# A change to a kernel

A Trainium2 kernel in raw Bass. Each change is traced through the code before it is run; then its result is given, and at the end why.

## The inputs

From the reference program:

~~~python
kernel_name = 'mk_conv_preact_d4_conv_nchw64_r2_ab813c'
~~~

The reference program's inputs, by name, type and shape:

~~~text
x: float32 [16, 32, 32, 32]
L0_conv_codebooks: float32 [8, 512, 32]
L1_conv_w_hidden: float32 [192, 32]
L1_conv_b_hidden: float32 [192]
L1_conv_w_dw: float32 [192, 3, 3]
L1_conv_b_dw: float32 [192]
L1_conv_w_proj: float32 [32, 64]
L1_conv_b_proj: float32 [32]
L1_conv_ln_w: float32 [64]
L1_conv_ln_b: float32 [64]
L2_conv_w_ud: float32 [32, 32, 9]
L2_conv_b_ud: float32 [32]
L2_conv_w_du: float32 [32, 32, 9]
L2_conv_b_du: float32 [32]
L2_conv_w_lr: float32 [32, 32, 9]
L2_conv_b_lr: float32 [32]
L2_conv_w_rl: float32 [32, 32, 9]
L2_conv_b_rl: float32 [32]
L3_conv_w_off: float32 [18, 32, 3, 3]
L3_conv_b_off: float32 [18]
L3_conv_g_gn_off: float32 [18]
L3_conv_b_gn_off: float32 [18]
L3_conv_w_dsc: float32 [32, 32, 9, 1]
L3_conv_b_dsc: float32 [32]
L3_conv_g_gn: float32 [32]
L3_conv_b_gn: float32 [32]
~~~

## The kernel

This version passes the check below. Parts that the changes do not touch are left out, as marked.

~~~python
from contextlib import ExitStack
import concourse.bass as bass
from concourse import mybir
F32 = mybir.dt.float32
BF16 = mybir.dt.bfloat16
F16 = mybir.dt.float16
U32 = mybir.dt.uint32
ALU = mybir.AluOpType
ACT = mybir.ActivationFunctionType
AX_X = mybir.AxisListType.X
P = 128
B, C, H, W = 16, 32, 32, 32
G = P // C
J = B // G
HW = H * W
BANK = 512
EPS = 1e-5
START = 1
NC, K = 8, 512
HALF = HW // 2
# ... lines 21 to 46 left out
def block_l0(nc, ps, X, io, const, w1):
    ident16, iota, eps = const["ident16"], const["iota"], const["eps"]
    minus_iota, one, block_ones = const["minus_iota"], const["one"], const["block_ones"]
    with ExitStack() as ctx:
        def t(name, shape, dt=F32):
            return ctx.enter_context(nc.sbuf_tensor("l0_" + name, shape, dt))
        semaphores = []
        def sem(name):
            semaphores.append(ctx.enter_context(nc.semaphore("l0_" + name)))
            return semaphores[-1]
# ... lines 57 to 60 left out
        rstd = t("rstd", [P, J])
# ... lines 62 to 133 left out
        def periods(eng, period, drain):
# ... lines 135 to 187 left out
        def _(pe):
# ... lines 189 to 237 left out
            def period(w, i, scoring, par, use):
# ... lines 239 to 241 left out
                for k in range(SLOTS):
                    if scoring:
                        scores(w, i, par, k)
                    if k == 0 and mid:
# ... lines 246 to 251 left out
                        if vi == 0:
                            pe.wait_ge(s_pick_slot[vp], START + (16 if use is None else (use + (1 - vp)) * 16))
# ... lines 254 to 286 left out
        def _(act):
# ... lines 288 to 302 left out
            def deviation(n, js):
                act.wait_ge(s_gn[n], START + 3 * len(js))
                nc.scalar.activation(std[:, js.start:js.stop], mv[:, js.start:js.stop, 1], ACT.Sqrt,
                                     bias=eps[:]).then_inc(s_std, 1)
            deviation(0, range(1))
            def distance(v, i, n):
                g = FARS["act"][n]
                nc.scalar.activation(away[:, n, :], ib16[:, i % 2, g, :], ACT.Abs,
                                     bias=minus_iota[:, 1:2]).then_inc(s_away, 1)
            def far(v, i, n):
                act.wait_ge(s_away, START + v * len(FARS["act"]) + (n + 1))
                nc.scalar.activation(onehot[:, i % 2, FARS["act"][n], 1, :], away[:, n, :], ACT.Relu,
                                     bias=one[:], scale=-1.0).then_inc(s_far["act"], 1)
            def period(w, i, scoring, par, use):
                early, fresh, mid, late = (back(w, i, par, n) for n in (1, 2, 3, 4))
                for k in range(SLOTS):
# ... lines 319 to 340 left out
                    if k == 5 and late:
# ... lines 342 to 345 left out
                        nc.scalar.activation(signed[:], ps[:, PICK, :], ACT.Sign,
                                             bias=const["minus_tiny"][:]).then_inc(s_sign, 1)
# ... lines 348 to 355 left out
        def _(pool):
            pool.wait_ge(s_cb, START + 16)
            nc.gpsimd.tensor_tensor(cb_left[:, :, 0], cb[:, :, 1], cb[:, :, 0], ALU.subtract).then_inc(s_cbp, 1)
            nc.gpsimd.tensor_tensor(cb_left[:, :, 1], cb[:, :, 0], cb[:, :, 1], ALU.add).then_inc(s_cbp, 1)
            pool.wait_ge(s_cbp, START + 2)
            nc.gpsimd.tensor_scalar(cb[:, :, 0], cb_left[:, :, 0], 0.5, None, ALU.mult).then_inc(s_cbp, 1)
            nc.gpsimd.tensor_scalar(cb[:, :, 1], cb_left[:, :, 1], -0.5, None, ALU.mult).then_inc(s_cbp, 1)
            count = 4
            left, other = cb, cb_left
            for a in range(PARTS):
# ... lines 366 to 369 left out
                if a + 1 < PARTS:
                    for kind in range(2):
                        pool.wait_ge(s_cbp, START + count)
                        nc.gpsimd.tensor_tensor(other[:, :, kind], left[:, :, kind], cbp[:, :, kind, a],
                                                ALU.subtract).then_inc(s_cbp, 1)
# ... lines 375 to 377 left out
            for i in range(UNITS):
                pool.wait_ge(s_res, START + i + 1)
                xi = X[:, i * HALF:(i + 1) * HALF]
                nc.gpsimd.tensor_tensor(xi, xi, res[:, i, :], ALU.add).then_inc(s_kept, 1)
            pool.wait_ge(s_ct, START + 16 * G)
            nc.gpsimd.tensor_tensor(ct[:, :, PAIRED:], ct[:, :, PAIRED:], ct[:, :, :PAIRED],
                                    ALU.subtract).then_inc(s_diff, 1)
# ... lines 385 to 389 left out
            def period(w, i, scoring, par, use):
                early, fresh, mid, done = (back(w, i, par, n) for n in (1, 2, 3, 5))
                if done:
# ... lines 393 to 395 left out
                    nc.gpsimd.tensor_tensor(signed[:], signed[:], step[:, vi % KEPT, :],
                                            ALU.mult).then_inc(s_signed, 1)
                if fresh:
                    near(fresh[0], fresh[1], 2)
                if done:
# ... lines 401 to 403 left out
                    nc.gpsimd.tensor_tensor(res[:, vi, :], res[:, vi, :], signed[:],
                                            ALU.subtract).then_inc(s_res, 1)
# ... lines 406 to 417 left out
                if mid:
# ... lines 419 to 421 left out
                    nc.gpsimd.tensor_tensor(product[:, vi % 2, :], res[:, vi, :], step[:, vi % KEPT, :],
                                            ALU.mult).then_inc(s_product, 1)
# ... lines 424 to 427 left out
        def _(dve):
            dve.wait_ge(s_ct0, START + 16 * G)
            nc.vector.tensor_tensor(ct_slot[:, 0, PAIRED:], ct_slot[:, 0, PAIRED:], ct_slot[:, 0, :PAIRED],
                                    ALU.subtract).then_inc(s_diff0, 1)
            dve.wait_ge(s_square, START + 1)
            nc.vector.tensor_tensor(squares[:, :, PAIRED:], squares[:, :, PAIRED:], squares[:, :, :PAIRED],
                                    ALU.subtract).then_inc(s_square, 1)
            def measure(n, j):
                dve.wait_ge(s_x[j], START + 16 * G)
                for h in range(2):
                    at = j * HW + h * HALF
                    nc.vector.bn_stats(stats[:, j, h, :], X[:, at:at + HALF]).then_inc(s_gn[n], 1)
# ... lines 440 to 443 left out
            def invert(n, js):
                dve.wait_ge(s_std, START + n + 1)
                nc.vector.reciprocal(rstd[:, js.start:js.stop], std[:, js.start:js.stop]).then_inc(s_gn[n], 1)
                dve.wait_ge(s_gn[n], START + 3 * len(js) + 1)
            def normalise(j):
                for h in range(2):
                    at = j * HW + h * HALF
                    nc.vector.tensor_scalar(res[:, 2 * j + h, :], X[:, at:at + HALF], mv[:, j, 0:1],
                                            rstd[:, j:j + 1], ALU.subtract, ALU.mult).then_inc(s_res, 1)
# ... lines 453 to 463 left out
            first, rest = range(1), range(1, J)
# ... lines 465 to 470 left out
            nc.vector.scalar_tensor_tensor(out=csq_left[:], in0=csq[:], scalar=const["part_mask"][:, 0:1],
                                           in1=ps[:, 0, :], op0=ALU.mult, op1=ALU.add).then_inc(s_csq, 1)
# ... lines 473 to 477 left out
            nc.vector.scalar_tensor_tensor(out=csq_left[:], in0=csq[:], scalar=const["part_mask"][:, 1:2],
                                           in1=csq_left[:], op0=ALU.mult, op1=ALU.add).then_inc(s_csq, 1)
# ... lines 480 to 518 left out
            def settle(v, i):
                dve.wait_ge(s_sign, START + v + 1)
                nc.vector.tensor_tensor(signed[:], signed[:], step[:, i % KEPT, :], ALU.mult).then_inc(s_signed, 1)
                dve.wait_ge(s_signed, START + v + 1)
                nc.vector.tensor_tensor(res[:, i, :], res[:, i, :], signed[:], ALU.subtract).then_inc(s_res, 1)
            def leave(i):
                dve.wait_ge(s_res, START + ALL + i + 1)
                xi = X[:, i * HALF:(i + 1) * HALF]
                nc.vector.tensor_tensor(xi, xi, res[:, i, :], ALU.subtract).then_inc(s_out, 1)
            def drain(w, i, scoring, par, use):
                if scoring:
                    return period(w, i, scoring, par, use)
                early, fresh, mid, done = (back(w, i, par, n) for n in (1, 2, 3, 5))
# ... lines 532 to 546 left out
                if mid:
# ... lines 548 to 553 left out
                    nc.vector.tensor_tensor(product[:, vi % 2, :], res[:, vi, :], step[:, vi % KEPT, :],
                                            ALU.mult).then_inc(s_product, 1)
# ... lines 556 to 560 left out
PAIRS = H // PATCH
# ... lines 562 to 572 left out
def block_l1(nc, ps, X, io, const, w1):
    ident, eps = const["ident"], const["eps"]
    with ExitStack() as ctx:
        def t(name, shape, dt=F32):
            return ctx.enter_context(nc.sbuf_tensor("l1_" + name, shape, dt))
        semaphores = []
        def sem(name):
            semaphores.append(ctx.enter_context(nc.semaphore("l1_" + name)))
            return semaphores[-1]
# ... lines 582 to 584 left out
        rstd = t("rstd", [P, J])
        xpad = t("xpad", [P, J, H + 2, PADW])
        xt = t("xt", [P, 3, 3, HW])
        xi = t("xi", [P, 2, G, HW])
# ... lines 589 to 611 left out
        s_xi = [sem(f"xi{g}") for g in range(G)]
        s_conv = sem("conv")
# ... lines 614 to 623 left out
        s_yt = sem("yt")
# ... lines 625 to 632 left out
        def lay_tap(copy, n, j):
            kx, ky = divmod(n, 3)
# ... lines 635 to 640 left out
        def _(sp):
            def inside(g):
                for u in range(2):
                    sp.dma_start(xr[PIX * u + C:PIX * u + REST, g, :], io["l1_inside"][u]).then_inc(s_xi[g], 16)
            def tap(g, n):
                kx, ky = divmod(n, 3)
                rows = slice(C * g, C * g + C)
                if n < 8:
                    sp.dma_start(xi[C * (n % 4):C * (n % 4) + C, n // 4, g, :],
                                 xt[rows, kx, ky, :]).then_inc(s_xi[g], 16)
                else:
                    halves = xt[rows, kx, ky, :].rearrange("p (a u t) -> p u a t", u=2, t=P)
                    for u in range(2):
                        sp.dma_start(xr[PIX * u:PIX * u + C, g, :].rearrange("p (a t) -> p a t", t=P),
                                     halves[:, u]).then_inc(s_xi[g], 16)
# ... lines 656 to 671 left out
            for g in range(G):
                sp.wait_ge(s_xi[g], START + INSIDE_LOADS + TAP_LOADS * J)
        @block.tensor
        def _(pe):
            pe.wait_ge(s_wc, START + 1)
            def conv(g, j, pair):
                if pair == 0:
                    pe.wait_ge(s_xi[g], START + INSIDE_LOADS + (j + 1) * TAP_LOADS)
                done = (j * G + g) * PAIRS + 2 * pair
                for py in (2 * pair, 2 * pair + 1):
                    pe.wait_ge(s_qkv, START + done - 1 + py % 2 if done else START)
                    for n in range(2):
                        for u in range(2):
                            at = P * (2 * py + u)
                            pe.matmul(ps[:, CONV_BANKS[py % 2] + u, 0:HID], xi[:, n, g, at:at + P], wc[:, n, :],
                                      start=(n == 0), stop=False)
                for py in (2 * pair, 2 * pair + 1):
                    for u in range(2):
                        rows = slice(PIX * u, PIX * u + REST)
                        mm = pe.matmul(ps[:, CONV_BANKS[py % 2] + u, 0:HID], xr[rows, g, P * py:P * (py + 1)],
                                       wc[rows, 2, :], start=False, stop=True)
                    mm.then_inc(s_conv, 1)
            def dft(g, j, first):
                pe.wait_ge(s_qkv, START + j * (G * PAIRS) + (g + 1) * PAIRS)
# ... lines 696 to 705 stand in the diff
                                  qkv[rows, g, :, at:at + QC], start=True, stop=True).then_inc(s_dft, 1)
            def inverse(g, j):
                pe.wait_ge(s_prod, START + j * (2 * G) + (2 * g + 2))
# ... lines 709 to 720 left out
            def project(j):
                pe.wait_ge(s_yt, START + (j + 1) * G)
                for g in range(G):
                    for u in range(2):
                        rows = slice(QC * u, QC * (u + 1))
# ... lines 726 to 728 left out
            for pair in range(2):
                conv(0, 0, pair)
            for j in range(J):
                for g in range(G):
                    ahead = (g + 1, j) if g + 1 < G else (0, j + 1) if j + 1 < J else None
                    behind = (g - 1, j) if g else (G - 1, j - 1) if j else None
                    dft(g, j, j == 0)
                    if ahead is not None:
                        conv(*ahead, 0)
# ... lines 738 to 747 stand in the diff
        def _(act):
            for i, js in enumerate((range(1), range(1, J))):
                act.wait_ge(s_gn[i], START + 3 * len(js))
                nc.scalar.activation(std[:, js.start:js.stop], mv[:, js.start:js.stop, 1], ACT.Sqrt,
                                     bias=eps[:]).then_inc(s_std, 1)
# ... lines 753 to 758 left out
            def copy_qkv(g, j, pairs):
                for py in pairs:
                    act.wait_ge(s_conv, START + j * (G * PAIRS) + (g * PAIRS + py + 1))
                    act.wait_ge(s_pool, START + j * (3 * G) + 3 * (g + 1))
                    at = CONV_BANKS[py % 2]
                    nc.scalar.copy(qkv[:, g, 2 * py:2 * py + 2, :], ps[:, at:at + 2, 0:HID]).then_inc(s_qkv, 1)
            def copy_yt(g, j):
                act.wait_ge(s_tr, START + j * G + (g + 1))
                act.wait_ge(s_proj, START + j)
                nc.scalar.copy(yt[:, g, :], ps[:, 5, :]).then_inc(s_yt, 1)
            def add_bias(j):
                act.wait_ge(s_proj, START + j + 1)
                act.wait_ge(s_out, START + j * PAIRS)
                for u in range(2):
                    nc.scalar.activation(biased[:, u, :], ps[:, OUT_BANK + u, :], ACT.Identity,
                                         bias=bp[:]).then_inc(s_biased, 1)
            copy_qkv(0, 0, (0, 1, 2, 3))
            for j in range(J):
                for g in range(G):
                    ahead = (g + 1, j) if g + 1 < G else (0, j + 1) if j + 1 < J else None
                    behind = (g - 1, j) if g else (G - 1, j - 1) if j else None
                    for h in range(2):
                        act.wait_ge(s_dft, START + j * (4 * G) + (4 * g + h + 1))
                        act.wait_ge(s_prod, START + j * (2 * G) + (max(0, 2 * g - 1 + h) if g else 0))
                        nc.scalar.copy(qf[:, h, :], ps[0:PRODS, 2 + 2 * h, :]).then_inc(s_qf, 1)
                    if ahead is not None:
# ... lines 785 to 799 stand in the diff
                                act.wait_ge(s_xi[i], START + INSIDE_LOADS + (j + 1) * TAP_LOADS)
                        for n in range(3 * g, min(3 * g + 3, ACT_TAPS)):
                            lay_tap(nc.scalar.copy, n, j + 1).then_inc(s_xta, 1)
            copy_yt(G - 1, J - 1)
            add_bias(J - 1)
        @block.gpsimd
        def _(pool):
            for edge in (0, H + 1):
                nc.gpsimd.memset(xpad[:, :, edge, :], 0.0).then_inc(s_border, 1)
            for edge in (0, W + 1):
                nc.gpsimd.memset(xpad[:, :, 1:H + 1, edge:edge + 1], 0.0).then_inc(s_border, 1)
            pool.sem_inc(s_pool, 3 * G)
            for j in range(J):
                for g in range(G):
                    v = qkv[:, g, :, 2 * QC:3 * QC]
                    pool.wait_ge(s_ln, START + j * (G * LN_STEPS) + (g * LN_STEPS + 3))
                    nc.gpsimd.tensor_tensor(sq[:], cen[:], cen[:], ALU.mult).then_inc(s_pool, 1)
                    pool.wait_ge(s_ln, START + j * (G * LN_STEPS) + (g * LN_STEPS + 6))
                    nc.gpsimd.tensor_tensor(y[1][:], y[0][:], lnw[:, None, :].to_broadcast([P, TOKT, QC]),
                                            ALU.mult).then_inc(s_pool, 1)
                    pool.wait_ge(s_ln, START + j * (G * LN_STEPS) + (g * LN_STEPS + 7))
                    pool.wait_ge(s_tr, START + j * G + g)
                    nc.gpsimd.tensor_tensor(y[3][:], y[2][:], v, ALU.mult).then_inc(s_pool, 1)
        @block.vector
        def _(dve):
            for i, js in enumerate((range(1), range(1, J))):
                for j in js:
                    for h in range(2):
                        at = j * HW + h * HALF
                        nc.vector.bn_stats(stats[:, j, h, :], X[:, at:at + HALF]).then_inc(s_gn[i], 1)
# ... lines 830 to 833 left out
                nc.vector.reciprocal(rstd[:, js.start:js.stop], std[:, js.start:js.stop]).then_inc(s_gn[i], 1)
                dve.wait_ge(s_gn[i], START + 3 * len(js) + 1)
                for j in js:
                    nc.vector.tensor_scalar(xpad[:, j, 1:H + 1, 1:W + 1],
                                            X[:, j * HW:(j + 1) * HW].rearrange("p (y x) -> p y x", x=W),
                                            mv[:, j, 0:1], rstd[:, j:j + 1], ALU.subtract,
                                            ALU.mult).then_inc(s_xn, 1)
                if i == 0:
# ... lines 842 to 845 left out
                    nc.vector.tensor_tensor(wc[:], wd[:], wh[:],
                                            ALU.mult).then_inc(s_wc, 1)
# ... lines 848 to 856 left out
            for j in range(J):
                for g in range(G):
                    for h in range(2):
                        dve.wait_ge(s_dft, START + j * (4 * G) + (4 * g + h + 3))
                        dve.wait_ge(s_qf, START + j * (2 * G) + (2 * g + h + 1))
                        nc.vector.tensor_tensor(prod[:, h, :], qf[:, h, :], ps[0:PRODS, 3 + 2 * h, :],
                                                ALU.mult).then_inc(s_prod, 1)
# ... lines 864 to 868 left out
                    nc.vector.tensor_scalar(mean[:], msum[:], 1.0 / QC, None, ALU.mult).then_inc(s_ln, 1)
                    dve.wait_ge(s_ln, START + j * (G * LN_STEPS) + (base + 2))
                    nc.vector.tensor_tensor(cen[:], patches, mean[:, :, None].to_broadcast([P, TOKT, QC]),
                                            ALU.subtract).then_inc(s_ln, 1)
                    dve.wait_ge(s_pool, START + j * (3 * G) + (3 * G) + (3 * g + 1))
                    nc.vector.tensor_reduce(vsum[:], sq[:], AX_X, ALU.add).then_inc(s_ln, 1)
                    if j + 1 < J and g < 2:
                        for i in range(G):
                            dve.wait_ge(s_xi[i], START + INSIDE_LOADS + (j + 1) * TAP_LOADS)
# ... lines 878 to 882 left out
                    nc.vector.tensor_tensor(y[0][:], cen[:], prstd[:, :, None].to_broadcast([P, TOKT, QC]),
                                            ALU.mult).then_inc(s_ln, 1)
# ... lines 885 to 892 left out
MARGIN = TAPS // 2
BLK = W // G
ROW = BLK + 2
# ... lines 896 to 908 stand in the diff
    xz, xi, xstats, xmv, xstd, xrstd = (ahead[name] for name in ("xz", "xi", "xstats", "xmv", "std", "rstd"))
    with ExitStack() as ctx:
        def t(name, shape, dt=F32):
            return ctx.enter_context(nc.sbuf_tensor("l2_" + name, shape, dt))
        def sem(name):
            return ctx.enter_context(nc.semaphore("l2_" + name))
# ... lines 915 to 917 left out
        rstd = t("rstd", [P, J])
        xn = t("xn", [P, J, HW])
        rows = t("rows", [P, H, B, ROW])
        columns = t("columns", [P, W, B, ROW])
        wt = t("wt", [P, DIRS, len(SHIFTS), P])
        bias = t("bias", [P, DIRS])
# ... lines 924 to 937 left out
        s_next_xz = sem("next_xz")
        def line(d, n, shift=0):
            seq = rows if d < 2 else columns
            return seq[:, n, :, 1 + shift:1 + shift + BLK]
# ... lines 942 to 948 left out
        def bank(turn, n, half):
            z = ps[:, 2 * n + half, :]
            if turn == 0:
                b = J * n + 2 * half
                return z.rearrange("p (j y x) -> p j y x", j=2, y=H), \
                    rows[:, :, b:b + 2, 1:1 + BLK].rearrange("p y j x -> p j y x")
            first = 4 * BLK // 2 * half + n
            return z.rearrange("p (x b y) -> p x b y", x=BLK // 2, b=B), \
                columns[:, first:first + 4 * (BLK // 2 - 1) + 1:4, :, 1:1 + BLK]
        def leave(copy, e, turn, half, wait):
            wait(s_turned, START + 2 * turn + half + 1)
            for n in ((0, 1) if e == "dve" else (2, 3)):
                src, dst = bank(turn, n, half)
                copy(dst, src).then_inc(s_left[e], 1)
        block = ctx.enter_context(nc.Block())
        @block.sync
        def _(sp):
            sp.dma_start(wt[:], io["l2_w"]).then_inc(s_in, 16)
            sp.dma_start(bias[:], io["l2_b"]).then_inc(s_in, 16)
            for name in L3_WEIGHTS:
                sp.dma_start(w3[name][:], io[name]).then_inc(s_later, 16)
            sp.wait_ge(s_in, START + 32)
# ... lines 971 to 977 stand in the diff
                for edge in (0, ROW - 1):
                    nc.gpsimd.memset(seq[:, :, :, edge:edge + 1], 0.0).then_inc(s_border, 1)
            pool.wait_ge(s_turned, START + 2)
            nc.gpsimd.memset(xz[:], 0.0).then_inc(s_zero, 1)
            pool.wait_ge(s_zero, START + 1)
        @block.tensor
        def _(pe):
            def part(n):
                return slice(C * n, C * n + C)
            def move(dst, n, q, moving):
                return pe.matmul(ps[part(q), dst, :], ident[part(n), part(n)], moving, start=True, stop=True)
# ... lines 989 to 998 left out
            def step(d, i, parity, n):
                outs = [slice(m, m + P // 2) for m in (0, P // 2)]
# ... lines 1001 to 1005 left out
                for k, shift in enumerate(SHIFTS):
                    for u in range(2):
                        mm = pe.matmul(z[u], wt[:, d, k, outs[u]], line(d, previous(d, i), shift), start=False,
# ... lines 1009 to 1031 left out
        def _(act):
            for half in range(2):
                act.wait_ge(s_gn[half], START + 6)
                nc.scalar.activation(std[:, 2 * half:2 * half + 2], mv[:, 2 * half:2 * half + 2, 1], ACT.Sqrt,
                                     bias=eps[:]).then_inc(s_std, 1)
            act.wait_ge(s_border, START + 4)
            for turn in range(2):
                for half in range(2):
# ... lines 1040 to 1045 stand in the diff
            for half in range(2):
                js = range(2 * half, 2 * half + 2)
                for j in js:
                    for h in range(2):
                        at = j * HW + h * HALF
                        nc.vector.bn_stats(stats[:, j, h, :], X[:, at:at + HALF]).then_inc(s_gn[half], 1)
# ... lines 1052 to 1055 left out
                nc.vector.reciprocal(rstd[:, js.start:js.stop], std[:, js.start:js.stop]).then_inc(s_gn[half], 1)
                dve.wait_ge(s_gn[half], START + 7)
                for j in js:
                    nc.vector.tensor_scalar(xn[:, j, :], X[:, j * HW:(j + 1) * HW], mv[:, j, 0:1], rstd[:, j:j + 1],
                                            ALU.subtract, ALU.mult).then_inc(s_xn, 1)
# ... lines 1061 to 1063 left out
            def step(d, i, parity, n):
# ... lines 1065 to 1067 left out
                nc.vector.scalar_tensor_tensor(out=row, in0=z, scalar=bias[:, d:d + 1], in1=row,
# ... lines 1069 to 1079 left out
            def add_output(half, r):
                dve.wait_ge(s_turned, START + 4 + half + 1)
                xj = X[:, HW * 2 * half:HW * (2 * half + 2)].rearrange("p (j y r x) -> p r j y x", j=2, r=G, x=W)
                z = ps[:, 2 * r + half, :].rearrange("p (j y x) -> p j y x", j=2, x=W)
# ... lines 1084 to 1087 left out
            for h in range(2):
                nc.vector.bn_stats(xstats[:, 0, h, :], X[:, h * HALF:(h + 1) * HALF]).then_inc(s_next, 1)
            dve.wait_ge(s_next, START + 2)
            nc.vector.bn_aggr(xmv[:, 0, :], xstats[:, 0]).then_inc(s_next, 1)
# ... lines 1092 to 1096 left out
            nc.vector.tensor_scalar(xz[:, 0, 1:H + 1, 1:W + 1], X[:, 0:HW].rearrange("p (y x) -> p y x", x=W),
                                    xmv[:, 0, 0:1], xrstd[:, 0:1], ALU.subtract, ALU.mult).then_inc(s_next_xz, 1)
# ... lines 1099 to 1101 left out
SNAKE = 9
MID = SNAKE // 2
EPITCH = W + 2 * MID
CUT = EPITCH // 2
OFFC = SNAKE + 1
POINTS = [k for d in range(1, MID + 1) for k in (MID - d, MID + d)]
# ... lines 1108 to 1112 left out
ROWS = H // 2
TERMS, SUMS, RAMPS, CUMS = 6, 6, 3, 2
SIDE, CUM, RAMP, ACC = 0, 1, 3, 6
PARTIALS = 2 * C
FIRST_OF = [next(n for n, it in enumerate(ITEMS) if it[0] == k) for k in POINTS]
LAST_OF = [max(n for n, it in enumerate(ITEMS) if it[0] == k) for k in POINTS]
RAMP_OF = {}
for _n, (_k, _m) in enumerate(ITEMS):
    for _e in range(2):
        if _m:
            RAMP_OF[2 * _n + _e] = len(RAMP_OF)
NR = len(RAMP_OF)
# ... lines 1125 to 1130 stand in the diff
    START = 0
    eps = const["eps"]
    xz, xi, xstats, xmv, std, rstd = (ahead[name] for name in ("xz", "xi", "xstats", "xmv", "std", "rstd"))
    with ExitStack() as ctx:
        def t(name, shape, dt=F32):
            return ctx.enter_context(nc.sbuf_tensor("l3_" + name, shape, dt))
        def sem(name):
            return ctx.enter_context(nc.semaphore("l3_" + name))
        xe = t("xe", [P, J, EPITCH, EPITCH])
# ... lines 1140 to 1142 left out
        raw = t("raw", [P, 2, HW])
        stats = t("stats", [P, 2, 2, 6])
        mv = t("mv", [P, 2, 2])
# ... lines 1146 to 1151 stand in the diff
        y = t("y", [P, HW])
        term = t("term", [P, TERMS, HALF])
# ... lines 1154 to 1159 stand in the diff
        s_edge = sem("edge")
        s_down = sem("down")
        s_bend = sem("bend")
        s_conv = sem("conv")
# ... lines 1164 to 1183 left out
        GS = 9
        def grid(ap):
            return ap.rearrange("p (y x) -> p y x", x=W)
# ... lines 1187 to 1196 stand in the diff
                    sp.dma_start(out[J * g + j].rearrange("c h w -> c (h w)"),
                                 X[C * g:C * g + C, HW * j:HW * (j + 1)]).then_inc(s_store, 16)
            sp.wait_ge(s_store, START + 16 * G * J)
        @block.tensor
        def _(pe):
            def group_average(norm, j, a):
                pe.wait_ge(s_gs[norm], START + j * GS + (3 if a == 0 else 6))
                pe.matmul(ps[:, SIDE, a:a + 1], avg[:, norm, :],
                          mv[:, norm, 0:1] if a == 0 else gstat[:, norm, 1:2],
# ... lines 1206 to 1213 stand in the diff
                        mm = pe.matmul(grid(ps[C * g:C * g + C, bank, :]), w_off[:, ky, :], rows[:, :, 0:W],
                                       start=(ky == 0), stop=(ky == 2), skip_group_check=True)
                if kys[-1] == 2:
# ... lines 1217 to 1231 left out
            def accumulate(operands, first, last):
                for q, (k, values) in enumerate(operands):
                    for r in range(2):
                        rows = slice(PARTIALS * r, PARTIALS * (r + 1))
                        mm = pe.matmul(grid(ps[PARTIALS * q:PARTIALS * (q + 1), ACC + r, :]), w_dsc[rows, k, rows],
                                       values(rows), start=first, stop=last, skip_group_check=True)
                return mm
            def terms(p, i):
# ... lines 1240 to 1242 left out
                operands = [(ITEMS[n][0], lambda rows, b=(p * NI + n) % SUMS: grid(isum[rows, b, :]))
                            for n in (2 * i, 2 * i + 1)]
                accumulate(operands, i == 0, i == NI // 2 - 1).then_inc(s_used, 1)
            def own_rows(p, o):
                j, h = divmod(p, 2)
                at = MID + ROWS * h
                accumulate([(k, lambda rows, k=k: xe[rows, j, at:at + ROWS, k:k + W]) for k in OWN[o]], False, False)
# ... lines 1250 to 1318 left out
            pe.wait_ge(s_raw[1], START + PASSES - 1)
            join(PASSES - 1)
            for a in range(2):
# ... lines 1322 to 1327 stand in the diff
            def copy_raw(norm, j, h):
                if norm == 0:
                    act.wait_ge(s_conv, START + j * 2 + (h + 1))
# ... lines 1331 to 1337 left out
                nc.scalar.activation(raw[:, norm, HALF * h:HALF * (h + 1)], ps[:, bank, :], ACT.Identity,
                                     bias=cols[:, 3 * norm:3 * norm + 1]).then_inc(s_raw[norm], 1)
            def group_std(norm, j):
                act.wait_ge(s_gavg[norm], START + j * 2 + 2)
                nc.scalar.activation(gstat[:, norm, 2:3], ps[:, SIDE, 1:2], ACT.Sqrt,
                                     bias=eps[:]).then_inc(s_gstd[norm], 1)
            def offsets(j):
                act.wait_ge(s_gs[0], START + j * GS + GS)
                act.wait_ge(s_off, START + j + 1)
                nc.scalar.activation(off[:], raw[:, 0, :], ACT.Tanh, bias=gstat[:, 0, 5:6],
                                     scale=gstat[:, 0, 4:5]).then_inc(s_rounded, 1)
# ... lines 1349 to 1358 left out
            def output(j):
# ... lines 1360 to 1362 left out
                nc.scalar.activation(y[:], raw[:, 1, :], ACT.Relu, bias=gstat[:, 1, 5:6],
                                     scale=gstat[:, 1, 4:5]).then_inc(s_y, 1)
# ... lines 1365 to 1374 left out
            halves = [slice(HALF * h, HALF * (h + 1)) for h in range(2)]
            for at in halves:
                nc.scalar.activation(off[:, at], raw[:, 0, at], ACT.Tanh, bias=gstat[:, 0, 5:6],
                                     scale=gstat[:, 0, 4:5]).then_inc(s_first_rounded, 1)
            for h, at in enumerate(halves):
                act.wait_ge(s_first_rounded, START + h + 1)
                nc.scalar.copy(rounded[:, at], off[:, at]).then_inc(s_first_rounded, 1)
            for h, at in enumerate(halves):
                act.wait_ge(s_first_left, START + h + 1)
                nc.scalar.copy(rounded[:, at], left[:, at]).then_inc(s_first_rounded, 1)
# ... lines 1385 to 1393 stand in the diff
                        act.wait_ge(s_term, START + p * NT + 2 * FIRST_OF[c] + 2)
                        for e, sign in enumerate((1.0, -1.0)):
                            q = p * NR + RAMP_OF[2 * n + e]
# ... lines 1397 to 1399 left out
                            nc.scalar.activation(ps[:, RAMP + q % RAMPS, :], ps[:, CUM + (p * NP + c) % CUMS, :],
                                                 ACT.Relu, bias=minus[:, m:m + 1], scale=sign).then_inc(s_ramp, 1)
# ... lines 1402 to 1432 left out
        def _(pool):
            a, b = MID, MID + W
            def extend(j):
                image = xe[:, j]
                edges = [(image[:, a:b, 0:a], image[:, a:b, a:a + 1].to_broadcast([P, H, MID])),
                         (image[:, a:b, b:], image[:, a:b, b - 1:b].to_broadcast([P, H, MID])),
                         (image[:, 0:a, :], image[:, a:a + 1, :].to_broadcast([P, MID, EPITCH])),
                         (image[:, b:, :], image[:, b - 1:b, :].to_broadcast([P, MID, EPITCH]))]
                pool.wait_ge(s_xe, START + j + 1)
                for i, (dst, src) in enumerate(edges):
                    if i == 2:
                        pool.wait_ge(s_edge, START + j * 4 + 2)
                    nc.gpsimd.tensor_copy(dst, src).then_inc(s_edge, 1)
            def slope(j, half):
                pool.wait_ge(s_edge, START + j * 4 + 4)
                at = slice(0, CUT + 1) if half == 0 else slice(CUT + 1, EPITCH - 1)
                nc.gpsimd.tensor_tensor(down[:, j % 2, at], xe[:, j, at.start + 1:at.stop + 1, :], xe[:, j, at, :],
                                        ALU.subtract).then_inc(s_down, 1)
            def bow(j, half):
                pool.wait_ge(s_down, START + j * 2 + half + 1)
                at = slice(0, CUT) if half == 0 else slice(CUT, EPITCH - 2)
                nc.gpsimd.tensor_tensor(bend[:, j % 2, at], down[:, j % 2, at.start + 1:at.stop + 1, :],
                                        down[:, j % 2, at, :], ALU.subtract).then_inc(s_bend, 1)
            def add_output(j, half):
                pool.wait_ge(s_y, START + j + 1)
# ... lines 1458 to 1470 stand in the diff
                    pool.wait_ge(s_term, START + p * NT + (2 * n + 2))
                    it = p * NI + n
                    if it >= SUMS:
                        pool.wait_ge(s_used, START + (it - SUMS) // 2 + 1)
                    t0 = (p * NT + 2 * n) % TERMS
# ... lines 1476 to 1481 stand in the diff
                            bow(j + 1, n // 6)
                    if h == 0 and j >= 2 and n in (6, 12):
                        add_output(j - 2, n // 6 - 1)
            for half in range(2):
# ... lines 1486 to 1495 stand in the diff
                    nc.vector.bn_stats(xstats[:, j, h, :], X[:, at:at + HALF]).then_inc(s_gn, 1)
            dve.wait_ge(s_gn, START + 2 * (J - 1))
            for j in range(1, J):
                nc.vector.bn_aggr(xmv[:, j, :], xstats[:, j]).then_inc(s_gn, 1)
# ... lines 1500 to 1508 stand in the diff
                if h == 1:
                    dve.wait_ge(s_gs[norm], START + j * GS + 2)
                    nc.vector.bn_aggr(mv[:, norm, :], stats[:, norm]).then_inc(s_gs[norm], 1)
            def spread_of(norm, j):
                g = gstat[:, norm, :]
                dve.wait_ge(s_gavg[norm], START + j * 2 + 1)
                nc.vector.tensor_scalar(g[:, 7:8], ps[:, SIDE, 0:1], -1.0, None, ALU.mult).then_inc(s_gs[norm], 1)
# ... lines 1516 to 1518 left out
                nc.vector.tensor_scalar(g[:, 1:2], g[:, 0:1], g[:, 0:1], mv[:, norm, 1:2],
                                        ALU.mult, ALU.add).then_inc(s_gs[norm], 1)
            def gain_of(norm, j):
# ... lines 1522 to 1525 left out
                nc.vector.tensor_scalar(g[:, 4:5], g[:, 3:4], cols[:, 3 * norm + 1:3 * norm + 2], None,
                                        ALU.mult).then_inc(s_gs[norm], 1)
                dve.wait_ge(s_gs[norm], START + j * GS + 8)
                nc.vector.tensor_scalar(g[:, 5:6], g[:, 4:5], g[:, 7:8], cols[:, 3 * norm + 2:3 * norm + 3],
                                        ALU.mult, ALU.add).then_inc(s_gs[norm], 1)
            def first_left(j):
                dve.wait_ge(s_rounded, START + 3 * j - 1)
                nc.vector.scalar_tensor_tensor(out=left[:], in0=rounded[:], scalar=part_mask[:, 0:1], in1=off[:],
                                               op0=ALU.mult, op1=ALU.add).then_inc(s_left, 1)
            def second_left(j):
                dve.wait_ge(s_rounded, START + 3 * j)
                nc.vector.scalar_tensor_tensor(out=off[:], in0=rounded[:], scalar=part_mask[:, 1:2], in1=left[:],
                                               op0=ALU.mult, op1=ALU.add).then_inc(s_left, 1)
# ... lines 1539 to 1542 left out
            halves = [slice(HALF * h, HALF * (h + 1)) for h in range(2)]
            for a, (src, dst) in enumerate(((off, left), (left, off))):
                for h, at in enumerate(halves):
                    dve.wait_ge(s_first_rounded, START + 2 * a + h + 3)
                    nc.vector.scalar_tensor_tensor(out=dst[:, at], in0=rounded[:, at], scalar=part_mask[:, a:a + 1],
                                                   in1=src[:, at], op0=ALU.mult, op1=ALU.add).then_inc(s_first_left, 1)
            for p in range(PASSES):
                j, h = divmod(p, 2)
                for n, (k, m) in enumerate(ITEMS):
# ... lines 1552 to 1556 left out
                    for e in range(2):
# ... lines 1558 to 1564 left out
                        dst = grid(term[:, q % TERMS, :])
                        if m == 0:
                            at = MID - e + ROWS * h
                            nc.vector.scalar_tensor_tensor(
                                out=dst, in0=grid(ps[:, CUM + (p * NP + c) % CUMS, :]), scalar=0.0,
                                in1=down[:, j % 2, at:at + ROWS, k:k + W], op0=ALU.min if e else ALU.max,
                                op1=ALU.mult).then_inc(s_term, 1)
                        else:
                            at = MID + (-m if e else m) - 1 + ROWS * h
                            nc.vector.scalar_tensor_tensor(
                                out=dst, in0=grid(ps[:, RAMP + (p * NR + RAMP_OF[2 * n + e]) % RAMPS, :]), scalar=1.0,
                                in1=bend[:, j % 2, at:at + ROWS, k:k + W], op0=ALU.mult,
                                op1=ALU.mult).then_inc(s_term, 1)
# ... lines 1578 to 1631 left out
def lay_out(inputs, np):
# ... lines 1633 to 1680 left out
        for k, shift in enumerate(SHIFTS):
# ... lines 1682 to 1708 left out
    for c, k in enumerate(POINTS):
        for i in range(k, MID) if k < MID else range(MID + 1, k + 1):
# ... lines 1711 to 1713 left out
    at = np.arange(P)
# ... lines 1715 to 1718 left out
    a["l3_minus"] = np.tile(-np.arange(MID, dtype=f)[None], (P, 1))
    return {n: np.ascontiguousarray(v) for n, v in a.items()}
def build_program(nc, io, out):
    with ExitStack() as ctx:
        def t(name, shape, dt=F32):
            return ctx.enter_context(nc.sbuf_tensor(name, shape, dt))
        X = t("X", [P, J * HW])
        ps = ctx.enter_context(nc.psum_tensor("ps", [P, 8, BANK], F32))
        const = {name: t("c_" + name, list(io[name].shape), io[name].dtype) for name in CONSTS}
        with ExitStack() as early:
            w1 = {name: early.enter_context(nc.sbuf_tensor("w_" + name, list(io[name].shape), F32))
                  for name in L1_WEIGHTS}
            block_l0(nc, ps, X, io, const, w1)
            block_l1(nc, ps, X, io, const, w1)
        w3 = {name: t("w_" + name, list(io[name].shape), F32) for name in L3_WEIGHTS}
# ... lines 1734 to 1740 stand in the diff
    import numpy as np
    import concourse.bacc as bacc
    from concourse.bass_utils import run_bass_kernel_spmd
# ... lines 1744 to 1747 left out
    out = nc.dram_tensor("out", (B, C, H, W), F32, kind="ExternalOutput").ap()
# ... lines 1749 to 1751 left out
~~~

## The check

Each version is built for the chip and then run in the instruction-level simulator with its race detector on. The run must end, and the outputs must be finite and agree with the reference within bounds. A version can fail by a data race, a semaphore race, a deadlock, NaN or inf, wrong values, a read of memory that it has not written, or a refusal by the build. The simulator fills memory that was never written with NaN and refuses most reads of bytes that still belong to an earlier tile.

## Change 1, to the kernel above

~~~diff
--- before.py
+++ after.py
@@ -696,10 +696,11 @@
                 pe.wait_ge(s_prod, START + j * (2 * G) + 2 * g)
                 if not first or g >= 1:
                     pe.wait_ge(s_ln, START + j * (G * LN_STEPS) + ((g - 1) * LN_STEPS + 3))
-                    pe.wait_ge(s_yt, START + j * G + (g - 1))
                 if g == 2 and not first:
                     pe.wait_ge(s_biased, START + j * 2)
                 for m, at in ((fa, 0), (fb, QC)):
+                    if at and (not first or g >= 2):
+                        pe.wait_ge(s_yt, START + j * G + (g - 1))
                     for h in range(2):
                         rows = slice(PIX * h, PIX * (h + 1))
                         pe.matmul(ps[0:PRODS, 2 + 2 * h + (at > 0), :], m[rows, :],
@@ -738,10 +739,10 @@
                     inverse(g, j)
                     if g == 1 and j:
                         project(j - 1)
+                    if ahead is not None:
+                        conv(*ahead, 1)
                     if behind is not None:
                         turn(*behind)
-                    if ahead is not None:
-                        conv(*ahead, 1)
             turn(G - 1, J - 1, False)
             project(J - 1)
         @block.scalar
@@ -785,15 +786,13 @@
                         copy_qkv(*ahead, (0, 1))
                     if g == 1 and j:
                         add_bias(j - 1)
-                    if behind is not None:
-                        copy_yt(*behind)
-                    if ahead is not None:
-                        copy_qkv(*ahead, (2,))
                     act.wait_ge(s_ln, START + j * (G * LN_STEPS) + (g * LN_STEPS + 4))
                     nc.scalar.activation(pstd[:], vsum[:], ACT.Sqrt, bias=eps[:],
                                          scale=1.0 / QC).then_inc(s_pstd, 1)
                     if ahead is not None:
-                        copy_qkv(*ahead, (3,))
+                        copy_qkv(*ahead, (2, 3))
+                    if behind is not None:
+                        copy_yt(*behind)
                     if j + 1 < J:
                         if g == 0:
                             for i in range(G):
@@ -896,13 +895,12 @@
 SHIFTS = (-1, 0, 1)
 STEPS = H - 1
 DIRS = 4
-def load_columns(sp, xz, xi, j, s_xi):
+def load_columns(eng, xz, xi, j, groups, at, done):
     flat = xz[:, j].rearrange("p y x -> p (y x)")
-    for h, at in enumerate((slice(0, UPPER), slice(UPPER, SHIFTED))):
-        for g in range(G):
-            for kx in range(3):
-                sp.dma_start(xi[C * kx:C * kx + C, g, at],
-                             flat[C * g:C * g + C, kx + at.start:kx + at.stop]).then_inc(s_xi[h], 16)
+    for g in groups:
+        for kx in range(3):
+            eng.dma_start(xi[C * kx:C * kx + C, g, at],
+                          flat[C * g:C * g + C, kx + at.start:kx + at.stop]).then_inc(done, 16)
 def block_l2(nc, ps, X, io, const, w3, ahead, s_xi):
     START = 0
     ident, eps = const["ident"], const["eps"]
@@ -971,7 +969,7 @@
             sp.wait_ge(s_later, START + 16 * len(L3_WEIGHTS))
             sp.wait_ge(s_zero, START + 1)
             sp.wait_ge(s_next_xz, START + 1)
-            load_columns(sp, xz, xi, 0, s_xi)
+            load_columns(sp, xz, xi, 0, range(0, 2), PIECES[0], s_xi[0])
         @block.gpsimd
         def _(pool):
             for seq in (rows, columns):
@@ -1040,6 +1038,8 @@
                     leave(nc.scalar.copy, "act", turn, half, act.wait_ge)
             act.wait_ge(s_next, START + 3)
             nc.scalar.activation(xstd[:, 0:1], xmv[:, 0:1, 1], ACT.Sqrt, bias=eps[:]).then_inc(s_next_std, 1)
+            act.wait_ge(s_next_xz, START + 1)
+            load_columns(act, xz, xi, 0, range(2, G), PIECES[0], s_xi[1])
         @block.vector
         def _(dve):
             dve.sem_inc(s_line, 1)
@@ -1125,6 +1125,8 @@
 TERM_OF = {q: t for t, q in RAMP_OF.items()}
 SHIFTED = (H + 2) * PADW - 2
 UPPER = (ROWS + 2) * PADW
+PIECES = (slice(0, UPPER), slice(UPPER, SHIFTED))
+LOADS = 16 * 3 * G
 OWN = ((0, 1), (2, 3), (4, 5), (6, 7), (8,))
 L3_WEIGHTS = ("l3_w_off", "l3_avg", "l3_cols", "l3_sums", "l3_part_mask", "l3_minus", "l3_w_dsc", "l3_stack")
 def block_l3(nc, ps, X, io, const, w3, ahead, s_xi, out):
@@ -1146,6 +1148,7 @@
         gstat = t("gstat", [P, 2, 8])
         off = t("off", [P, HW])
         left = t("left", [P, HW])
+        shift = t("shift", [P, J])
         rounded = t("rounded", [P, HW], BF16)
         parts = t("parts", [P, 2, HW], BF16)
         ones = t("ones", [P, NP, P], BF16)
@@ -1154,6 +1157,7 @@
         isum = t("isum", [P, SUMS, HALF])
         partial = t("partial", [P, 2, HALF])
         s_gn = sem("gn")
+        s_shift = sem("shift")
         s_std = sem("std")
         s_xz = sem("xz")
         s_xe = sem("xe")
@@ -1187,10 +1191,11 @@
         block = ctx.enter_context(nc.Block())
         @block.sync
         def _(sp):
+            load_columns(sp, xz, xi, 0, range(0, 2), PIECES[1], s_xi[2])
             for j in range(1, J):
                 sp.wait_ge(s_xz, START + j)
                 sp.wait_ge(s_conv, START + 2 * j)
-                load_columns(sp, xz, xi, j, s_xi)
+                load_columns(sp, xz, xi, j, range(G), slice(0, SHIFTED), s_xi[4])
             for j in range(J):
                 sp.wait_ge(s_out, START + 2 * (j + 1))
                 for g in range(G):
@@ -1206,8 +1211,11 @@
                           start=True, stop=True).then_inc(s_gavg[norm], 1)
             def offset_conv(j, h, kys, bank=SIDE):
                 for ky in kys:
-                    if ky == 0:
-                        pe.wait_ge(s_xi[h], (j + 1) * (16 * 3 * G))
+                    if ky == 0 and j == 0:
+                        for e in range(2):
+                            pe.wait_ge(s_xi[2 * h + e], LOADS // 2)
+                    if ky == 0 and j:
+                        pe.wait_ge(s_xi[4], j * LOADS)
                     for g in range(G):
                         at = (ky + ROWS * h) * PADW
                         rows = xi[:, g, at:at + ROWS * PADW].rearrange("p (y x) -> p y x", x=PADW)
@@ -1322,6 +1330,7 @@
                 group_average(1, J - 1, a)
         @block.scalar
         def _(act):
+            load_columns(act, xz, xi, 0, range(2, G), PIECES[1], s_xi[3])
             act.wait_ge(s_gn, START + 3 * (J - 1))
             nc.scalar.activation(std[:, 1:], xmv[:, 1:, 1], ACT.Sqrt, bias=eps[:]).then_inc(s_std, 1)
             nc.scalar.copy(ones[:], sums[:]).then_inc(s_ones, 1)
@@ -1385,9 +1394,17 @@
             for h, at in enumerate(halves):
                 act.wait_ge(s_first_left, START + h + 3)
                 nc.scalar.copy(parts[:, 0, at], off[:, at]).then_inc(s_off, 1)
+            def normalise(j, dst, done):
+                if j == 1:
+                    act.wait_ge(s_shift, START + 1)
+                nc.scalar.activation(dst, grid(X[:, j * HW:(j + 1) * HW]), ACT.Identity, bias=shift[:, j:j + 1],
+                                     scale=rstd[:, j:j + 1]).then_inc(done, 1)
             for p in range(PASSES):
                 j, h = divmod(p, 2)
                 for n, (k, m) in enumerate(ITEMS):
+                    if h == 0 and j + 1 < J and n == 0:
+                        normalise(j + 1, xz[:, j + 1, 1:H + 1, 1:W + 1], s_xz)
+                        normalise(j + 1, xe[:, j + 1, MID:MID + H, MID:MID + W], s_xe)
                     if m:
                         c = POINTS.index(k)
                         act.wait_ge(s_cum, START + p * NP + (c + 1))
@@ -1458,13 +1475,11 @@
                 at = j * HW + half * HALF
                 xj = X[:, at:at + HALF]
                 nc.gpsimd.tensor_tensor(xj, xj, y[:, half * HALF:(half + 1) * HALF], ALU.add).then_inc(s_out, 1)
-            for j in range(J):
-                extend(j)
-                if j == 0:
-                    for half in range(2):
-                        slope(0, half)
-                    for half in range(2):
-                        bow(0, half)
+            extend(0)
+            for half in range(2):
+                slope(0, half)
+            for half in range(2):
+                bow(0, half)
             for p in range(PASSES):
                 j, h = divmod(p, 2)
                 for n in range(NI):
@@ -1476,6 +1491,8 @@
                     nc.gpsimd.tensor_tensor(isum[:, it % SUMS, :], term[:, t0, :], term[:, t0 + 1, :],
                                             ALU.add).then_inc(s_sum, 1)
                     if j + 1 < J and n in (3, 9):
+                        if h == 0 and n == 3:
+                            extend(j + 1)
                         if h == 0:
                             slope(j + 1, n // 6)
                         else:
@@ -1486,10 +1503,8 @@
                 add_output(J - 2, half)
         @block.vector
         def _(dve):
-            def normalise(j, dst, done):
-                nc.vector.tensor_scalar(dst, grid(X[:, j * HW:(j + 1) * HW]), xmv[:, j, 0:1],
-                                        rstd[:, j:j + 1], ALU.subtract, ALU.mult).then_inc(done, 1)
-            normalise(0, xe[:, 0, MID:MID + H, MID:MID + W], s_xe)
+            nc.vector.tensor_scalar(xe[:, 0, MID:MID + H, MID:MID + W], grid(X[:, 0:HW]), xmv[:, 0, 0:1],
+                                    rstd[:, 0:1], ALU.subtract, ALU.mult).then_inc(s_xe, 1)
             for j in range(1, J):
                 for h in range(2):
                     at = j * HW + h * HALF
@@ -1500,9 +1515,8 @@
             dve.wait_ge(s_std, START + 1)
             nc.vector.reciprocal(rstd[:, 1:], std[:, 1:]).then_inc(s_gn, 1)
             dve.wait_ge(s_gn, START + 3 * (J - 1) + 1)
-            for j in range(1, J):
-                normalise(j, xz[:, j, 1:H + 1, 1:W + 1], s_xz)
-                normalise(j, xe[:, j, MID:MID + H, MID:MID + W], s_xe)
+            nc.vector.scalar_tensor_tensor(out=shift[:, 1:], in0=xmv[:, 1:, 0], scalar=-1.0, in1=rstd[:, 1:],
+                                           op0=ALU.mult, op1=ALU.mult).then_inc(s_shift, 1)
             def moments(norm, j, h):
                 dve.wait_ge(s_raw[norm], START + j * 2 + (h + 1))
                 nc.vector.bn_stats(stats[:, norm, h, :], raw[:, norm, HALF * h:HALF * (h + 1)]).then_inc(s_gs[norm], 1)
@@ -1734,7 +1748,7 @@
         ahead = {"xz": t("l3_xz", [P, J, H + 2, PADW]), "xi": t("l3_xi", [3 * C, G, (H + 2) * PADW]),
                  "xstats": t("l3_xstats", [P, J, 2, 6]), "xmv": t("l3_xmv", [P, J, 2]),
                  "std": t("l3_std", [P, J]), "rstd": t("l3_rstd", [P, J])}
-        s_xi = [ctx.enter_context(nc.semaphore("l3_xi_" + name)) for name in ("upper", "lower")]
+        s_xi = [ctx.enter_context(nc.semaphore("l3_xi_" + name)) for name in ("upper_sp", "upper_act", "lower_sp", "lower_act", "rest")]
         block_l2(nc, ps, X, io, const, w3, ahead, s_xi)
         block_l3(nc, ps, X, io, const, w3, ahead, s_xi, out)
 def kernel(**inputs):
~~~

### Trace

1. Hunks in order.
- 696 (l1 `dft`): the `s_yt` wait moves from before both halves to before `at = QC`, with condition `not first or g >= 2`. Banks 2 to 5.
- 738 (l1 PE): `conv(*ahead, 1)` goes before `turn(*behind)`.
- 785 (l1 ACT): `copy_yt(behind)` and `copy_qkv` of 2 move after the `pstd` Sqrt.
- 896, 971, 1040 (l2): `load_columns` takes engine, groups, slice, semaphore. SP loads groups 0,1 and ACT 2,3 of the upper piece.
- 1125: `PIECES`, `LOADS`.
- 1146, 1154: `shift` [P,4], `s_shift`.
- 1187, 1322: l3 SP and ACT load the lower piece; later images use `s_xi[4]`.
- 1206: new PE waits.
- 1385: ACT `normalise` into `xz` and `xe`.
- 1458, 1476: Pool `extend(j+1)` moves into the passes.
- 1486, 1500: DVE keeps only image 0 and computes `shift`.
- 1734: five `s_xi`.

2. l1, number of units u = 4j+g. `dft` writes `2 + 2 * h + (at > 0)`: fa goes to banks 2 and 4, fb to 3 and 5. `copy_yt` reads `ps[:, 5, :]`. Question: does fa need the removed wait? Bank 5 is not touched by fa. The qf copies of u-1 read banks 2 and 4; `s_prod >= 2u` stands before both halves, and each product waited on `s_qf`. Readers of the normalisation input are covered by the retained `s_ln` wait. So of the two halves the moved wait guards only fb, which is where `dft` writes bank 5.

3. Value of that wait: `j*G + (g-1)` = u-1, the copy of unit u-2. u=0: skipped. u=1: the value is 0, and the new condition skips it; no copy exists yet, and `turn(0)` comes later on PE. u=2: needs 1, made by `copy_yt(0)` in ACT trip 1. u=4: `not first`, needs 3, made in trip 3. u=15: needs 14, made in trip 14. Each is one ACT trip earlier, so ACT does not wait on itself.

4. Cycle test, trip u. PE: dft(u), conv(u+1,0), inverse(u), project, conv(u+1,1), turn(u-1). ACT: qf(u), copy_qkv(u+1; 0,1), add_bias, pstd(u), copy_qkv(u+1; 2,3), copy_yt(u-1).
conv(u+1,1) waits `s_qkv` at 4(u+1)+1 and +2, made by ACT before pstd. pstd(u) needs `s_ln` step 4 of u, after inverse(u) and Pool's `sq`. Pool reaches `sq`(u) after y[3](u-1), which waits `s_tr >= u-1`, that is turn(u-2), in PE trip u-1. No turn(u-1) is required. copy_qkv 2,3 need conv(u+1,1), now earlier on PE. copy_yt(u-1) needs `s_tr >= u`, the trip's last PE work. turn(u-1) needs y[3](u-1), which needs pstd(u-1) from ACT trip u-1. No cycle on the printed lines.

5. project at u=4j+1 waits `s_yt >= 4j`: copy_yt(4j-1) is in ACT trip 4j. add_bias(j-1) waits `s_proj >= j`; project precedes conv(ahead,1), so it needs nothing later. copy_yt at g=1 waits `s_proj >= j`, met by then; at g=0 it needs only j-1.

6. `s_qkv` order remains 0,1,2,3, so dft(u+1), waiting 4(u+2), still counts all four pieces. turn(u-1) writes bank 5 after dft(u)'s fb content was consumed, since inverse(u) waits `s_prod >= 2u+2`; dft(u+1)'s fb then waits copy_yt(u-1). The waits within `turn` are left out.

7. l2 loads. The ACT loads wait only `s_next_xz >= 1`, with no `s_zero`. Are zeroed borders ordered? Their bytes come from Pool's memset of all of `xz`. DVE overwrites the interior of the same tensor and then increments `s_next_xz`; the wait by DVE on `s_zero` would be in 1092 to 1096, left out. That overwrite would itself conflict with the memset without such an order, so ACT inherits it if it stands there. The new `PIECES` name is module level, read only when the function runs.

8. Pieces and counts. Two groups times three taps times 16 = 96 = `LOADS // 2` on each of `s_xi[0..3]`. `offset_conv(0,0)` reads rows 0 to 17, all below `UPPER` = 18*PADW. `offset_conv(0,1)` starts at row 16, partly in the upper piece; it waits `s_xi[2]`, `s_xi[3]`, and the PE queue has passed the upper waits for half 0. Lower loads in l3 have no wait, but SP and ACT each passed `s_next_xz` in l2. Destinations are disjoint by group and column range.

9. Later images. `s_xi[4]` gets 12 DMAs, 192, per image; PE waits 192, 384, 576. The Trainium skill's DMA page warns that two DMAs sharing a semaphore can fill each other's count. Load j+1 is issued only after `s_conv >= 2(j+1)`, after PE saw load j in full, so only the full sum of one image's loads is outstanding. The overwrite of `xi` by load 1 follows conv of image 0, which waited on all four piece semaphores.

10. `shift`. DVE waits `s_gn` at 10: six stats, three aggregates, one reciprocal. So `xmv` and `rstd` are complete. The op gives -mean*rstd on [P,3]. ACT waits `s_shift >= 1` at j==1, its first normalise. The ACTIVATE computes `func(scale*in + bias)`, as the Trainium skill's ScalarE page states, hence rstd*X - mean*rstd, the same value as before up to rounding. Both [P,1] operands are legal.

11. `s_xe`: DVE adds the first, ACT the next three. Can `extend(0)`, waiting 1, be met by ACT's increment? ACT's comes after `s_shift`, incremented by a later DVE instruction on a strict FIFO after several waits; DVE's is first. `extend(j+1)` waits j+2: 2, 3, 4, met at ACT trip n=0 of pass 2j. `s_xz` reaches j for load j.

12. Pass order. At p=0, ACT normalises image 1 before any ramp, waiting only on the early DVE work. Pool at n=3 extends, then `slope(1,0)` waits `s_edge >= 8`. For j=3 `j + 1 < J` fails in both these places, on ACT and on Pool. The PE positions of `offset_conv(j+1)` are in 1250 to 1318, left out; were one in a pass before 2j, PE would wait on ACT's later pass. `raw[:, 0, :]` is single-buffered and rewritten only after image j's offsets were read, which puts it near pass 2j.

13. PE `own_rows` reads `xe[rows, j, ...]` with no printed wait, and edges now arrive late. Its calls use start False, so `terms(p, 0)` with `first` must precede; its sums come from terms multiplied by `down[:, j % 2]`, which follows `extend(j)` through `s_edge`. Thus interior and edges are ordered for j>=1. X of image j+1 is read before its `add_output`, much later.

14. Weighing. No fault is established. The riskiest new access is the late `xe[:, j+1]`, closed by `pool.wait_ge(s_xe, START + j + 1)` and the `s_edge` wait in `slope`. The remaining risk is a deadlock through unseen PE placement in l3. The forecast is that the version passes.

Verdict before the run: it passes the check (chance of passing: 85 in 100).

### Result

The version failed with a data race.

~~~text
PsumBankConflict: PSUM bank conflict (core 0): PE WRITE(ps) and the earlier Activation READ(ps) both use PSUM bank 5, partitions 0-31, and nothing orders them: the earlier instruction is Activation instruction #1374 and engine PE is only synchronized with Activation instructions through #1373.
Prior Instruction I-11143 : ACT TensorCopy wait:S[l1_proj]>=4 out=[dt.float32@l1_yt_set+1024:[[2048, 128], [1, 512]]] in=[dt.float32@ps_set+2560:[[4096, 128], [1, 512]]]  update:S[l1_yt]++1
Current Instruction I-10715 :  PE Matmult wait:S[l1_pool]>=61 out=[dt.float32@ps_set+2560:[[4096, 128], [1, 128]]] in=[dt.float32@c_ident_set:[[128, 128], [1, 128]], dt.float32@l1_y3_set:[[512, 128], [1, 128]]] start_tensor_calc=True stop_tensor_calc=True is_transpose=True tile_size=(128, 128) tile_position=(0, 0) 
~~~

## Trying a fix

The PE transpose waits `l1_pool` >= 61 = 1 + 12 + 48, so it belongs to the final `turn(G - 1, J - 1, False)`, unit 15. The ACT copy waits `l1_proj` >= 4 and writes `l1_yt` + 1024, so it is `copy_yt(2, 3)`, unit 14, reading bank 5. Formerly that copy stood before the Sqrt into `pstd` of unit 15, whose result leads through `y[3]` to count 61. Moving `copy_yt(*behind)` after the Sqrt removed that order. Turns inside the loop stay covered: `dft` of unit u waits for the copy of unit u-2 before fb. No `dft` precedes the last turn, so PE never waits for copy 14. A repair can supply that wait; placed before the last turn, it keeps the new ACT order.

~~~diff
--- before.py
+++ after.py
@@ -744,4 +744,5 @@
                     if behind is not None:
                         turn(*behind)
+            pe.wait_ge(s_yt, START + J * G - 1)
             turn(G - 1, J - 1, False)
             project(J - 1)
~~~

Fifteen copies, units 0 to 14, bring `s_yt` to START + 15, exactly the new count. Copy 14 needs `turn` of unit 14, in PE trip 15, and `project(2)`, in trip 13; both precede the wait, so no cycle arises. Copy 15 needs the last turn and cannot be counted early. The message comes at the end of l1, so the l2 and l3 changes remain unproven, above all the late `xz` and `xe` writes and the left-out PE placement. Passing is likelier than not. Chance of passing: 82 in 100.

The patched version passed the check.

The run confirms that the wait closes the reported conflict and that no fault hidden behind it fails the check; no hunk was tested alone, and the patched version was not run on a chip. The patch cures the fault and holds back only the last `turn` and what PE issues after it. "No `dft` precedes the last turn" is false: `dft` of unit 15 does, but covers copies 0 to 13. "PE never waits for copy 14" is false: `project(J - 1)` does, too late. The chain from the Sqrt to `y[3]` rests partly on left-out lines.

## Why change 1 failed

Two engines' accesses to one PSUM bank and quadrant need a wait between them, directly or through a chain. Before the change the chain through the `pstd` Sqrt gave it for the last `turn`, because ACT issued the copy ahead of the Sqrt; some waits of that chain are unprinted. By the Trainium skill's PSUM page, a TensorE write overlapping a ScalarE read there raises `PSUM_COLLISION` with wrong data, so a chip is exposed too. The overlap was not run on a chip; the DVE and Pool work between the Sqrt and the last `turn` may hide it.

The trace in hindsight. Step 6 failed: "dft(u+1)'s fb then waits copy_yt(u-1)". It holds up to u=14, but it was taken as if a `dft` followed every unit. For u=15 none does; the printed line after the loop is `turn(G - 1, J - 1, False)`. Step 4 traced general trips and never reached that tail.

Step 3 had the deciding number, u=15 needing 14, yet used it only to exclude a cycle. Set against `copy_yt` of unit 14 in ACT trip 15, it would have shown that no printed PE wait before the last `turn` covers that copy except through the order that the change removed; the waits inside `turn` are left out, and the message shows that they do not cover it either. The loss of the old order, `copy_yt` then `pstd`, was visible in the third hunk of change 1. Step 14 therefore ranked an l3 deadlock above the real fault; the patched version passed the check with the l3 hunks in place.

To carry over. When a copy out of a PSUM bank moves behind an instruction whose result leads to that bank's next write, check which wait still orders the copy before the write, and check separately the write issued after the loop, where the next trip's wait does not exist.
